# A change to a kernel

A Trainium2 kernel in raw Bass. Each change is traced through the code before it is run; then its result is given, and at the end why.

## The inputs

From the reference program:

~~~python
kernel_name = 'mk_cond_resid_d1_seqx_r4_6250b3'
_drawn_inputs = setup_inputs
def setup_inputs(seed: int=0):
    np.random.seed(seed)
    _w = jnp.asarray
    def _rec_inputs():
        import jax
        import jax.numpy as jnp
        _rk = jax.random.key(seed)
        x = -0.0003929 + 0.9999 * jax.random.normal(jax.random.fold_in(_rk, 1), (8, 256, 256), jnp.float32)
        _lenS = 256 - jax.random.randint(jax.random.fold_in(_rk, 7), (8,), 0, max(1, 256 // 4) + 1, jnp.int32)
        _lenS2 = 256 - jax.random.randint(jax.random.fold_in(_rk, 8), (8,), 0, max(1, 256 // 4) + 1, jnp.int32)
        itok_B_0_7 = jax.random.randint(jax.random.fold_in(_rk, 11), (8,), 0, 8, jnp.int32)
        return (x, itok_B_0_7)
    x, itok_B_0_7 = _rec_inputs()
    def _L0_cond_setup():
        import jax, jax.numpy as jnp
        import numpy as np
        B, S, D, F = (32, 128, 256, 1024)
        R_COMMON, R_DOMAIN, E = (16, 16, 8)
        ALPHA = 2.0
        def _expert_lora(x, expert_ids, Wa, Wb):
            Ab = Wa[expert_ids]
            Bb = Wb[expert_ids]
            low = jnp.einsum('bsd,brd->bsr', x, Ab)
            return ALPHA * jnp.einsum('bsr,bor->bso', low, Bb)
        key = jax.random.key(seed)
        ks = jax.random.split(key, 12)
        sd = lambda k, shape: jax.random.normal(k, shape, dtype=jnp.float32) * (1.0 / np.sqrt(shape[-1]))
        return {'hidden_states': jax.random.normal(ks[0], (B, S, D), dtype=jnp.float32), 'expert_ids': jax.random.randint(ks[1], (B,), 0, E, dtype=jnp.int32), 'wi': sd(ks[2], (F, D)), 'wo': sd(ks[3], (D, F)), 'common_wi_a': sd(ks[4], (R_COMMON, D)), 'common_wi_b': sd(ks[5], (F, R_COMMON)), 'common_wo_a': sd(ks[6], (R_COMMON, F)), 'common_wo_b': sd(ks[7], (D, R_COMMON)), 'experts_wi_a': sd(ks[8], (E, R_DOMAIN, D)), 'experts_wi_b': sd(ks[9], (F, R_DOMAIN)) * jnp.ones((E, 1, 1)) * 0.0 + sd(ks[9], (E, F, R_DOMAIN)), 'experts_wo_a': sd(ks[10], (E, R_DOMAIN, F)), 'experts_wo_b': sd(ks[11], (E, D, R_DOMAIN))}
    _L0_cond_all = _L0_cond_setup()
    _L0_cond_in = {k: v for k, v in _L0_cond_all.items() if k in ('wi', 'wo', 'common_wi_a', 'common_wi_b', 'common_wo_a', 'common_wo_b', 'experts_wi_a', 'experts_wi_b', 'experts_wo_a', 'experts_wo_b')}
    del _L0_cond_all
    return {'x': x, 'itok_B_0_7': itok_B_0_7, 'L0_cond_wi': _L0_cond_in['wi'], 'L0_cond_wo': _L0_cond_in['wo'], 'L0_cond_common_wi_a': _L0_cond_in['common_wi_a'], 'L0_cond_common_wi_b': _L0_cond_in['common_wi_b'], 'L0_cond_common_wo_a': _L0_cond_in['common_wo_a'], 'L0_cond_common_wo_b': _L0_cond_in['common_wo_b'], 'L0_cond_experts_wi_a': _L0_cond_in['experts_wi_a'], 'L0_cond_experts_wi_b': _L0_cond_in['experts_wi_b'], 'L0_cond_experts_wo_a': _L0_cond_in['experts_wo_a'], 'L0_cond_experts_wo_b': _L0_cond_in['experts_wo_b']}
def setup_inputs(seed=0):
    import zlib
    import numpy as np
    out = dict(_drawn_inputs(seed))
    spreads = {}
    factors = {}
    for name, (base, spread) in spreads.items():
        noise = np.random.default_rng([zlib.crc32(name.encode()), seed]).standard_normal(out[name].shape)
        drawn = base * np.exp(spread * noise) if base else spread * noise
        out[name] = jnp.asarray(drawn.astype(out[name].dtype))
    for name, factor in factors.items():
        out[name] = (out[name] * factor).astype(out[name].dtype)
    return out
~~~

## The kernel

This version passes the check below. Parts that the changes do not touch are left out, as marked.

~~~python
from contextlib import ExitStack
import concourse.bass as bass
from concourse import mybir
F32 = mybir.dt.float32
F32R = mybir.dt.float32r
I32 = mybir.dt.int32
ALU = mybir.AluOpType
ACT = mybir.ActivationFunctionType
HI, LO = 0, 1
ALPHA = 2.0
def conditional_ffn(nc, x, ids, wi, wo, c_wi_a, c_wi_b, c_wo_a, c_wo_b, e_wi_a, e_wi_b, e_wo_a, e_wo_b, out):
    P = 128
    B, S, D = x.shape
    F = wi.shape[0]
    E, R, _ = e_wi_a.shape
    KD = D // P
    MF = F // P
    PAIR = 2
    T = PAIR * S
    TT = T // P
    STEPS = B // PAIR
    ER = E * R
    LOW = 4 * R
    KL = 3 * R
    WIN = D + R
    WC = R + D + R
    BANK = 512
    PB = BANK // P
    assert ER == P and T == BANK and STEPS * PAIR == B and 2 * LOW == P and 2 * R == 32
    B_PART, B_LO, LOW_LO = [HI, HI, LO, HI], 2 * R, 0
    BO_PART, BO_LO, TL_LO = [LO, HI, HI], 0, 2 * R
    WIN_AT = [0, R]
    OUT_AT = [R, 0]
    RANK_AT = [0, D]
    xv = x.rearrange("b s d -> (b s) d").rearrange("(q t p) d -> q p t d", p=P, t=TT)
    ov = out.rearrange("b s d -> (b s) d").rearrange("(q t p) d -> q t p d", p=P, t=TT)
    bi_parts = nc.dram_tensor("bi_parts", [2, ER, F], F32, kind="Internal").ap()
    bo_parts = nc.dram_tensor("bo_parts", [2, ER, D], F32, kind="Internal").ap()
    with ExitStack() as ctx:
        def sb(name, shape, dt=F32):
            return ctx.enter_context(nc.sbuf_tensor(name, shape, dt))
        def sem(name):
            return ctx.enter_context(nc.semaphore(name))
        bank_h = [ctx.enter_context(nc.psum_tensor(f"bank_h{i}", [P, BANK], F32)) for i in range(4)]
        bank_o = [ctx.enter_context(nc.psum_tensor(f"bank_o{i}", [P, BANK], F32)) for i in range(2)]
        bank_x = [ctx.enter_context(nc.psum_tensor(f"bank_x{i}", [P, BANK], F32)) for i in range(2)]
        out_bank = [bank_h[0], bank_h[1], bank_o[0], bank_o[1]]
        tl_bank = [bank_h[2], bank_h[3], bank_h[2], bank_h[3]]
        ident = sb("ident", [P, P])
        idt = sb("idt", [1, B], I32)
        wi_nat = sb("wi_nat", [P, MF, D])
        wo_nat = sb("wo_nat", [P, KD, F])
        ai_nat = sb("ai_nat", [ER, D])
        aic_nat = sb("aic_nat", [R, D])
        ao_nat = sb("ao_nat", [ER, F])
        aoc_nat = sb("aoc_nat", [KL, F])
        bi_raw = sb("bi_raw", [P, E, MF * R])
        bi_nat = sb("bi_nat", [P, MF, ER])
        bic_nat = sb("bic_nat", [P, MF, R])
        bo_raw = sb("bo_raw", [P, E, KD * R])
        bo_nat = sb("bo_nat", [P, KD, ER])
        boc_nat = sb("boc_nat", [P, KD, R])
        bi0_raw = sb("bi0_raw", [P, PAIR, MF, R])
        bi0_nat = sb("bi0_nat", [P, PAIR, MF, P])
        bo0_raw = sb("bo0_raw", [P, PAIR, KD, R])
        bo0_nat = sb("bo0_nat", [P, PAIR, KD, KL])
        boc0_nat = sb("boc0_nat", [P, KD, KL])
        wiT = [sb(f"wiT{s}", [P, KD, F], F32R) for s in (HI, LO)]
        aiT = [sb(f"aiT{s}", [P, KD * ER + KD * R], F32R) for s in (HI, LO)]
        aoT = [sb(f"aoT{s}", [P, MF, ER], F32R) for s in (HI, LO)]
        biT = [sb(f"biT{s}", [ER, F], F32R) for s in (HI, LO)]
        boT = [sb(f"boT{s}", [ER, D], F32R) for s in (HI, LO)]
        aoc_stack = sb("aoc_stack", [KL, F], F32R)
        boc_stack = sb("boc_stack", [KL, D], F32R)
        wcat = [sb(f"wcat{s}", [P, MF, WC], F32R) for s in (HI, LO)]
        ai_stack = sb("ai_stack", [P, PAIR, KD, P], F32R)
        bi_stack = sb("bi_stack", [P, PAIR, F], F32R)
# ... lines 78 to 83 left out
        lo_sb = sb("lo_sb", [P, P // R, R])
        lo_stack = [sb(f"lo_stack{i}", [KL, P], F32R) for i in range(2)]
        o_sb = sb("o_sb", [P, TT, D])
        ids_in, x_in = sem("ids_in"), sem("x_in")
        wi_in = [sem(f"wi_in{i}") for i in range(2)]
        wo_in, ai_in, ao_in, bi_in, bo_in = (sem(n) for n in ("wo_in", "ai_in", "ao_in", "bi_in", "bo_in"))
        bi0_in, bo0_in, bic_in, boc_in, aoc_in = (sem(n) for n in ("bi0_in", "bo0_in", "bic_in", "boc_in", "aoc_in"))
        ident_zero, ident_ready = sem("ident_zero"), sem("ident_ready")
        nat_ready = sem("nat_ready")
        wt_done, wt_hi, wt_out = sem("wt_done"), sem("wt_hi"), sem("wt_out")
        aoc_hi, aoc_lo = sem("aoc_hi"), sem("aoc_lo")
        common_ready = sem("common_ready")
        parts_out = sem("parts_out")
        ai_ready, ao_ready = sem("ai_ready"), [sem(f"ao_ready{b}") for b in range(PAIR)]
        bi_loaded, bo_loaded = sem("bi_loaded"), [sem(f"bo_loaded{b}") for b in range(PAIR)]
# ... lines 99 to 104 left out
        fin_done, added, stored = sem("fin_done"), sem("added"), sem("stored")
        def group(name, bank, wait, tiles=(), products=(), hi=(), lo=(), add=()):
            return dict(name=name, bank=bank, wait=wait, tiles=tiles, products=products, hi=hi, lo=lo, add=add)
        def scatter(ap, n, at=0):
            def view(t):
                return t.rearrange("n (p j) -> n j p", j=n)[:, at:at + PB, :]
            return view(ap)
        def g_wi(k, half, bank):
            tiles = [(bank[:, i * P:(i + 1) * P], wi_nat[:, half * PB + i, k * P:(k + 1) * P]) for i in range(PB)]
            to = [wiT[s][:, k, half * BANK:(half + 1) * BANK] for s in (HI, LO)]
            return group(f"wi{k}{half}", bank, [(wi_in[half], 16)], tiles, hi=[(to[HI], bank[:, :], None)],
                         lo=[(to[LO], bank[:, :], to[HI], None)])
        def g_ai(bank):
            n = KD * ER + KD * R
            tiles = [(bank[:, k * ER:(k + 1) * ER], ai_nat[:, k * P:(k + 1) * P]) for k in range(KD)]
            tiles += [(bank[:, KD * ER + k * R:KD * ER + (k + 1) * R], aic_nat[:, k * P:(k + 1) * P]) for k in range(KD)]
            return group("ai", bank, [(ai_in, 32)], tiles, hi=[(aiT[HI][:, :], bank[:, 0:n], None)],
                         lo=[(aiT[LO][:, :], bank[:, 0:n], aiT[HI][:, :], None)])
        def g_bi0(b, half, bank):
            tiles = [(bank[:, i * P:(i + 1) * P], bi0_nat[:, b, half * PB + i, :]) for i in range(PB)]
            def rows(ap, at, n):
                return scatter(ap[at:at + n, b, :], MF, half * PB)
            src = bank[:, :].rearrange("n (j p) -> n j p", p=P)
            return group(f"bi0{b}{half}", bank, [(nat_ready, b + 1)], tiles, hi=[(rows(bi_stack, 0, P), src, None)],
                         lo=[(rows(bi_stack, at, R), src[at:at + R], rows(bi_stack, at, R), None)
                             for at in (B_LO, LOW + B_LO)])
        def columns_pk(ap):
            return ap.rearrange("n (p k) -> n k p", k=KD)
        def g_bo0(bank):
            tiles = [(bank[0:KL, (b * KD + k) * P:(b * KD + k + 1) * P], bo0_nat[:, b, k, :])
                     for b in range(PAIR) for k in range(KD)]
            hi, lo = [], []
            for b in range(PAIR):
                src = bank[0:KL, b * KD * P:(b + 1) * KD * P].rearrange("n (k p) -> n k p", p=P)
                lo_rows = columns_pk(bo_stack[BO_LO:BO_LO + R, b, :])
                hi.append((columns_pk(bo_stack[:, b, :]), src, None))
                lo.append((lo_rows, src[BO_LO:BO_LO + R], lo_rows, None))
            return group("bo0", bank, [(nat_ready, 3)], tiles, hi=hi, lo=lo)
        def g_boc(bank):
            tiles = [(bank[0:KL, k * P:(k + 1) * P], boc0_nat[:, k, :]) for k in range(KD)]
            src = bank[0:KL, 0:KD * P].rearrange("n (k p) -> n k p", p=P)
            lo_rows = columns_pk(boc_stack[BO_LO:BO_LO + R, :])
            return group("boc", bank, [(nat_ready, 3)], tiles, hi=[(columns_pk(boc_stack[:, :]), src, ALPHA)],
                         lo=[(lo_rows, src[BO_LO:BO_LO + R], lo_rows, ALPHA)])
        def g_fold(k, half, bank):
            f = slice(half * BANK, (half + 1) * BANK)
            wait = [(aoc_lo, 1), (wt_out, OUT["boc"])] if (k, half) == (0, 0) else []
            return group(f"fold{k}{half}", bank, wait,
                         products=[(bank[:, :], boc_stack[:, k * P:(k + 1) * P], aoc_stack[:, f])],
                         add=[(wo_nat[:, k, f], bank[:, :])])
        def g_wo(i, bank):
            tiles = [(bank[:, (jj * KD + k) * P:(jj * KD + k + 1) * P], wo_nat[:, k, (2 * i + jj) * P:(2 * i + jj + 1) * P])
                     for jj in range(2) for k in range(KD)]
            to = [wcat[s][:, 2 * i:2 * i + 2, R:R + D] for s in (HI, LO)]
            src = bank[:, :].rearrange("p (j d) -> p j d", d=D)
            return group(f"wo{i}", bank, [(wt_out, OUT["fold11"])] if i == 0 else [], tiles,
                         hi=[(to[HI], src, None)], lo=[(to[LO], src, to[HI], None)])
        def g_ao(half, bank):
            tiles = [(bank[:, i * ER:(i + 1) * ER], ao_nat[:, (half * PB + i) * P:(half * PB + i + 1) * P]) for i in range(PB)]
            to = [aoT[s][:, half * PB:(half + 1) * PB, :] for s in (HI, LO)]
            src = bank[:, :].rearrange("p (j n) -> p j n", n=ER)
            return group(f"ao{half}", bank, [(ao_in, 16)], tiles, hi=[(to[HI], src, None)],
                         lo=[(to[LO], src, to[HI], None)])
        def g_bi(half, bank):
            tiles = [(bank[:, i * P:(i + 1) * P], bi_nat[:, half * PB + i, :]) for i in range(PB)]
            src = bank[:, :].rearrange("n (j p) -> n j p", p=P)
            to = [scatter(biT[s][:, :], MF, half * PB) for s in (HI, LO)]
            return group(f"bi{half}", bank, [(nat_ready, 4)], tiles, hi=[(to[HI], src, None)],
                         lo=[(to[LO], src, to[HI], None)])
        def g_bo(bank):
            tiles = [(bank[:, k * P:(k + 1) * P], bo_nat[:, k, :]) for k in range(KD)]
            src = bank[:, 0:KD * P].rearrange("n (k p) -> n k p", p=P)
            to = [columns_pk(boT[s][:, :]) for s in (HI, LO)]
            return group("bo", bank, [(nat_ready, 5)], tiles, hi=[(to[HI], src, None)],
                         lo=[(to[LO], src, to[HI], None)])
        ORDER = ["wi00", "wi10", "wi01", "wi11", "ai", "bi000", "bi001", "bi010", "bi011", "bo0", "boc",
                 "fold00", "fold01", "fold10", "fold11", "ao0", "ao1", "wo0", "wo1", "wo2", "wo3", "bo", "bi0", "bi1"]
        OUT = {name: n + 1 for n, name in enumerate(ORDER)}
        HIS = {name: n + 1 for n, name in enumerate(x for x in ORDER if not x.startswith("fold"))}
        o0, o1, x0, x1 = bank_o[0], bank_o[1], bank_x[0], bank_x[1]
        G = {g["name"]: g for g in (
# ... lines 186 to 189 left out
        before, last_in = {}, {}
# ... lines 191 to 193 left out
            last_in[key] = name
        FIRST = ["wi00", "wi10", "wi01", "wi11", "ai", ("main", 0), "bi000", "bi001", ("main", 1), ("low",),
                 "bi010", "bi011", ("main", 2), "bo0", "boc", ("main", 3), ("lora", 0), ("lora", 1),
                 "fold00", "fold01", ("main", 4), ("lora", 2), ("lora", 3), "fold10", "fold11",
                 ("main", 5), ("lora", 4), "ao0", "ao1", ("main", 6), ("lora", 5), "wo0", "wo1",
                 ("main", 7), ("lora", 6), "wo2", "wo3", ("lora", 7), "bo", "bi0", "bi1"]
        block = ctx.enter_context(nc.Block())
        @block.sync
        def _(sp):
            sp.dma_start(idt[:, :], ids.rearrange("(o n) -> o n", o=1)).then_inc(ids_in, 16)
            sp.dma_start(wi_nat[:, 0:MF // 2, :], wi.rearrange("(j p) d -> p j d", p=P)[:, 0:MF // 2, :]).then_inc(wi_in[0], 16)
            sp.wait_ge(ids_in, 16)
            first = [sp.value_load(idt[0:1, b:b + 1], min_val=0, max_val=E - 1) for b in range(PAIR)]
            for b in range(PAIR):
                sp.dma_start(bi0_raw[:, b, :, :], e_wi_b[bass.ds(first[b], 1), :, :].rearrange("o (p j) r -> (o p) j r", p=P)
                             ).then_inc(bi0_in, 16)
            sp.dma_start(bic_nat[:, :, :], c_wi_b.rearrange("(p j) r -> p j r", p=P)).then_inc(bic_in, 16)
            for b in range(PAIR):
                sp.dma_start(bo0_raw[:, b, :, :], e_wo_b[bass.ds(first[b], 1), :, :].rearrange("o (p k) r -> (o p) k r", p=P)
                             ).then_inc(bo0_in, 16)
            sp.dma_start(wo_nat[:, :, :], wo.rearrange("(k p) f -> p k f", p=P)).then_inc(wo_in, 16)
            sp.dma_start(bi_raw[:, :, :], e_wi_b.rearrange("e (p j) r -> p e (j r)", p=P)).then_inc(bi_in, 16)
            sp.dma_start(bo_raw[:, :, :], e_wo_b.rearrange("e (p k) r -> p e (k r)", p=P)).then_inc(bo_in, 16)
            def expert_rows(step):
                rows = []
                for b in range(PAIR):
                    e = sp.value_load(idt[0:1, bass.ds(step * PAIR + b, 1)], min_val=0, max_val=E - 1)
                    rows.append(sp.snap(e * R))
                return rows
            def load_bi(rows):
                for b in range(PAIR):
                    for i, s in enumerate(B_PART):
                        sp.dma_start(bi_stack[i * R:(i + 1) * R, b, :].bitcast(F32),
                                     bi_parts[s, bass.ds(rows[b], R), :]).then_inc(bi_loaded, 16)
            def load_bo(rows, b):
                for i, s in enumerate(BO_PART):
                    at = i * R
                    sp.dma_start(bo_stack[at:at + R, b, :].bitcast(F32),
                                 bo_parts[s, bass.ds(rows[b], R), :]).then_inc(bo_loaded[b], 16)
            def store(step, t):
                sp.wait_ge(added, step * TT + t + 1)
                sp.dma_start(ov[step, t] if isinstance(step, int) else ov[bass.ds(step, 1), t, :, :].rearrange("o p d -> (o p) d"),
                             o_sb[:, t, :]).then_inc(stored, 16)
            sp.wait_ge(wt_out, OUT["bo"])
            for s in (HI, LO):
                sp.dma_start(bo_parts[s], boT[s][:, :].bitcast(F32)).then_inc(parts_out, 16)
            sp.wait_ge(wt_out, OUT["bi1"])
            for s in (HI, LO):
                sp.dma_start(bi_parts[s], biT[s][:, :].bitcast(F32)).then_inc(parts_out, 16)
            with sp.Fori(0, STEPS - 1) as q:
                rows = expert_rows(q + 1)
                sp.wait_ge(res_ready, q + 1)
                sp.wait_ge(xt_done, (q + 1) * KD)
                sp.dma_start(x_nat[:, :, :], xv[bass.ds(q + 1, 1), :, :, :].rearrange("o p t d -> (o p) t d")).then_inc(x_in, 16)
                sp.wait_ge(up_done, (q + 1) * MF)
                sp.wait_ge(parts_out, 64)
                load_bi(rows)
                store(q, 0)
                store(q, 1)
                sp.wait_ge(fin_done, q * TT + 2)
                load_bo(rows, 0)
                store(q, 2)
                store(q, 3)
                sp.wait_ge(fin_done, q * TT + 4)
                load_bo(rows, 1)
            for t in range(TT):
                store(STEPS - 1, t)
            sp.wait_ge(stored, STEPS * TT * 16)
        @block.gpsimd
        def _(pool):
            nc.gpsimd.memset(ident[:, :], 0.0).then_inc(ident_zero, 1)
            pool.wait_ge(ident_zero, 1)
            nc.gpsimd.affine_select(out=ident[:, :], in_=ident[:, :], compare_op=ALU.not_equal, fill=1.0, base=0,
                                    pattern=[[-1, P]], channel_multiplier=1).then_inc(ident_ready, 1)
            def spread_ai(b, at, src):
                hi, lo = (src(s).bitcast(F32) for s in (HI, LO))
                nc.gpsimd.tensor_copy(
                    ai_stack[:, b, :, at:at + 3 * R].rearrange("p k (i r) -> p k i r", r=R),
                    hi.unsqueeze(2).broadcast_to([P, KD, 3, R]))
                return nc.gpsimd.tensor_copy(ai_stack[:, b, :, at + 3 * R:at + 4 * R], lo)
            def experts(step):
                return [pool.value_load(idt[0:1, bass.ds(step * PAIR + b, 1)], min_val=0, max_val=E - 1)
                        for b in range(PAIR)]
            def copy_ai(at):
                for b in range(PAIR):
                    last = spread_ai(b, 0, lambda s: aiT[s][:, 0:KD * ER].rearrange("p (k n) -> p k n", k=KD)[
                        :, :, bass.ds(at[b], R)])
                last.then_inc(ai_ready, 1)
            def copy_ao(at, b):
                to = [0, R + D][b]
                for s in (HI, LO):
                    last = nc.gpsimd.tensor_copy(wcat[s][:, :, to:to + R], aoT[s][:, :, bass.ds(at[b], R)].bitcast(F32))
                last.then_inc(ao_ready[b], 1)
            def spread(to, src, blocks):
                return nc.gpsimd.tensor_copy(to.rearrange("p j (i r) -> p j i r", r=R),
                                             src.unsqueeze(2).broadcast_to([P, src.shape[1], blocks, R]))
            def spread_bi0(b):
                spread(bi0_nat[:, b, :, 0:LOW], bi0_raw[:, b, :, :], 4)
                spread(bi0_nat[:, b, :, LOW:P], bic_nat[:, :, :], 4).then_inc(nat_ready, 1)
            pool.wait_ge(bi0_in, 32)
            pool.wait_ge(bic_in, 16)
            spread_bi0(0)
            pool.wait_ge(ids_in, 16)
            pool.wait_ge(wt_out, OUT["ai"])
            for b in range(PAIR):
                last = spread_ai(b, LOW, lambda s: aiT[s][:, KD * ER:].rearrange("p (k n) -> p k n", k=KD))
            last.then_inc(common_ready, 1)
            at = [pool.snap(e * R) for e in experts(0)]
            copy_ai(at)
            spread_bi0(1)
            pool.wait_ge(bo0_in, 32)
            pool.wait_ge(boc_in, 16)
            for b in range(PAIR):
                spread(bo0_nat[:, b, :, :], bo0_raw[:, b, :, :], 3)
            spread(boc0_nat[:, :, :], boc_nat[:, :, :], 3).then_inc(nat_ready, 1)
            pool.wait_ge(bi_in, 16)
            nc.gpsimd.tensor_copy(bi_nat[:, :, :].rearrange("p j (e r) -> p j e r", r=R),
                                  bi_raw[:, :, :].rearrange("p e (j r) -> p j e r", r=R)).then_inc(nat_ready, 1)
            pool.wait_ge(bo_in, 16)
            nc.gpsimd.tensor_copy(bo_nat[:, :, :].rearrange("p k (e r) -> p k e r", r=R),
                                  bo_raw[:, :, :].rearrange("p e (k r) -> p k e r", r=R)).then_inc(nat_ready, 1)
            pool.wait_ge(wt_out, OUT["ao1"])
            for b in range(PAIR):
                copy_ao(at, b)
            with pool.Fori(0, STEPS - 1) as q:
                at = [pool.snap(e * R) for e in experts(q + 1)]
                pool.wait_ge(low_done, q + 1)
                copy_ai(at)
                pool.wait_ge(main_done, q * TT + 2)
                copy_ao(at, 0)
                pool.wait_ge(main_done, q * TT + 4)
                copy_ao(at, 1)
        @block.scalar
        def _(act):
            act.dma_start(x_nat[:, :, :], xv[0]).then_inc(x_in, 16)
            act.dma_start(wi_nat[:, MF // 2:, :], wi.rearrange("(j p) d -> p j d", p=P)[:, MF // 2:, :]).then_inc(wi_in[1], 16)
            act.dma_start(ai_nat[:, :], e_wi_a.rearrange("e r d -> (e r) d")).then_inc(ai_in, 16)
            act.dma_start(aic_nat[:, :], c_wi_a).then_inc(ai_in, 16)
            act.dma_start(boc_nat[:, :, :], c_wo_b.rearrange("(p k) r -> p k r", p=P)).then_inc(boc_in, 16)
            for i in range(3):
                act.dma_start(aoc_nat[i * R:(i + 1) * R, :], c_wo_a).then_inc(aoc_in, 16)
            act.dma_start(ao_nat[:, :], e_wo_a.rearrange("e r f -> (e r) f")).then_inc(ao_in, 16)
            def group_hi(name):
                g = G[name]
                if g["hi"]:
                    act.wait_ge(wt_done, OUT[name])
                    for out_, src, scale in g["hi"]:
                        last = nc.scalar.copy(out_, src) if scale is None else nc.scalar.mul(out_, src, scale)
                    last.then_inc(wt_hi, 1)
            def x_hi(step):
                for k in range(KD):
                    act.wait_ge(xt_done, step * KD + k + 1)
                    nc.scalar.copy(xT[HI][:, k, :], bank_x[k][:, :]).then_inc(xt_hi, 1)
            def lowi_hi(step):
                act.wait_ge(low_done, step + 1)
                nc.scalar.mul(low_stack[:, :], bank_x[0][:, :], ALPHA).then_inc(low_hi, 1)
            def hidden_hi(step, m):
                act.wait_ge(up_done, step * MF + m + 1)
                nc.scalar.activation(hid[HI][:, m, :], bank_h[m % 4][:, :], ACT.Relu).then_inc(hid_hi, 1)
            def low_copy(step, t):
                act.wait_ge(main_done, step * TT + t + 1)
                at = RANK_AT[t // (TT // PAIR)]
                ranks = out_bank[t][:, at:at + R]
                nc.scalar.copy(lo_sb[:, :, :], ranks.unsqueeze(1).broadcast_to([P, P // R, R])).then_inc(lo_copied, 1)
            def tl_part(step, t):
                act.wait_ge(tl_done, step * TT + t + 1)
                nc.scalar.mul(lo_stack[t % 2][:, :], tl_bank[t][0:KL, 0:P], ALPHA).then_inc(tl_hi, 1)
            def down(step, more):
                low_copy(step, 0)
                tl_part(step, 0)
                if more:
                    x_hi(step + 1)
                for t in range(1, TT):
                    low_copy(step, t)
                    tl_part(step, t)
                if more:
                    lowi_hi(step + 1)
            x_hi(0)
            for what in FIRST:
                if isinstance(what, str):
                    group_hi(what)
                    if what == "boc":
                        act.wait_ge(aoc_in, 3 * 16)
                        nc.scalar.copy(aoc_stack[:, :], aoc_nat[:, :]).then_inc(aoc_hi, 1)
                elif what[0] == "low":
                    lowi_hi(0)
                elif what[0] == "lora":
                    hidden_hi(0, what[1])
            with act.Fori(0, STEPS - 1) as q:
                down(q, True)
                for m in range(MF):
                    hidden_hi(q + 1, m)
            down(STEPS - 1, False)
        @block.vector
        def _(dve):
            def lo_part(out_, src, scale, hi):
                op = ALU.max if scale is None else ALU.mult
                return nc.vector.scalar_tensor_tensor(out=out_, in0=src, scalar=0.0 if scale is None else scale,
                                                      in1=hi.bitcast(F32), op0=op, op1=ALU.subtract)
            def group_out(name):
                g = G[name]
                if g["add"]:
                    dve.wait_ge(wt_done, OUT[name])
                    dve.wait_ge(wo_in, 16)
                    for part, src in g["add"]:
                        last = nc.vector.tensor_tensor(part, src, part, ALU.add)
                else:
                    dve.wait_ge(wt_hi, HIS[name])
                    for out_, src, hi, scale in g["lo"]:
                        last = (nc.vector.tensor_tensor(out_, src, hi.bitcast(F32), ALU.subtract) if scale is None
                                else lo_part(out_, src, scale, hi))
                last.then_inc(wt_out, 1)
            def x_lo(step):
                for k in range(KD):
                    dve.wait_ge(xt_hi, step * KD + k + 1)
                    nc.vector.tensor_tensor(xT[LO][:, k, :], bank_x[k][:, :], xT[HI][:, k, :].bitcast(F32),
                                            ALU.subtract).then_inc(xt_lo, 1)
            def keep_x(step):
                dve.wait_ge(x_in, (step + 1) * 16)
                if not isinstance(step, int):
                    dve.wait_ge(added, step * TT)
                nc.vector.tensor_copy(x_res[:, :, :], x_nat[:, :, :]).then_inc(res_ready, 1)
            def lowi_lo(step):
                dve.wait_ge(low_hi, step + 1)
                for at in (LOW_LO, LOW + LOW_LO):
                    rows = low_stack[at:at + R, :]
                    lo_part(rows, bank_x[0][at:at + R, :], ALPHA, rows).then_inc(low_lo, 1)
            def hidden_lo(step, m):
                dve.wait_ge(hid_hi, step * MF + m + 1)
                lo_part(hid[LO][:, m, :], bank_h[m % 4][:, :], None, hid[HI][:, m, :]).then_inc(hid_lo, 1)
            def tl_lo_part(step, t):
                dve.wait_ge(tl_hi, step * TT + t + 1)
                rows = lo_stack[t % 2][TL_LO:KL, :]
                lo_part(rows, tl_bank[t][TL_LO:KL, 0:P], ALPHA, rows).then_inc(tl_lo, 1)
            def add(step, t):
                b = t // (TT // PAIR)
                dve.wait_ge(fin_done, step * TT + t + 1)
                if t == 0:
                    dve.wait_ge(res_ready, step + 1)
                    dve.wait_ge(stored, step * TT * 16)
                nc.vector.tensor_tensor(o_sb[:, t, :], out_bank[t][:, OUT_AT[b]:OUT_AT[b] + D], x_res[:, t, :],
                                        ALU.add).then_inc(added, 1)
            def down(step, more):
                tl_lo_part(step, 0)
                if more:
                    x_lo(step + 1)
                add(step, 0)
                tl_lo_part(step, 1)
                add(step, 1)
                tl_lo_part(step, 2)
                tl_lo_part(step, 3)
                add(step, 2)
                add(step, 3)
                if more:
                    lowi_lo(step + 1)
                    keep_x(step + 1)
            x_lo(0)
            for what in FIRST:
                if isinstance(what, str):
                    group_out(what)
                    if what == "boc":
                        dve.wait_ge(aoc_hi, 1)
                        rows = aoc_stack[TL_LO:KL, :]
                        nc.vector.tensor_tensor(rows, aoc_nat[TL_LO:KL, :], rows.bitcast(F32), ALU.subtract).then_inc(aoc_lo, 1)
                elif what[0] == "low":
                    lowi_lo(0)
                    keep_x(0)
                elif what[0] == "lora":
                    hidden_lo(0, what[1])
            with dve.Fori(0, STEPS - 1) as q:
                down(q, True)
                for m in range(MF):
                    hidden_lo(q + 1, m)
            down(STEPS - 1, False)
        @block.tensor
        def _(pe):
            def run_group(name):
                g = G[name]
                for s, v in g["wait"]:
                    pe.wait_ge(s, v)
                if before[name]:
                    pe.wait_ge(wt_out, OUT[before[name]])
                for dst, src in g["tiles"]:
                    last = nc.tensor.transpose(dst, src, ident[0:src.shape[0], 0:src.shape[0]])
                for dst, lhsT, rhs in g["products"]:
                    last = nc.tensor.matmul(dst, lhsT, rhs, start=True, stop=True)
                last.then_inc(wt_done, 1)
            def transpose_x(step):
                pe.wait_ge(x_in, (step + 1) * 16)
                for k in range(KD):
                    for t in range(TT):
                        last = nc.tensor.transpose(bank_x[k][:, t * P:(t + 1) * P], x_nat[:, t, k * P:(k + 1) * P],
                                                   ident[:, :])
                    last.then_inc(xt_done, 1)
            def low_in(step, b):
                if b == 0:
                    pe.wait_ge(xt_lo, (step + 1) * KD)
                    pe.wait_ge(ai_ready, step + 1)
                cols = slice(b * S, (b + 1) * S)
                for k in range(KD):
                    for s in (HI, LO):
                        last = nc.tensor.matmul(bank_x[0][:, cols], ai_stack[:, b, k, :], xT[s][:, k, cols],
                                                start=(k == 0 and s == HI), stop=(k == KD - 1 and s == LO))
                if b == PAIR - 1:
                    last.then_inc(low_done, 1)
            def up_main(step, m):
                if m >= 4:
                    pe.wait_ge(hid_lo, step * MF + m - 3)
                f = slice(m * P, (m + 1) * P)
                for i, (k, sw, sx) in enumerate((k, sw, sx) for k in range(KD)
                                                for sw, sx in ((HI, HI), (HI, LO), (LO, HI))):
                    nc.tensor.matmul(bank_h[m % 4][:, :], wiT[sw][:, k, f], xT[sx][:, k, :], start=(i == 0), stop=False)
            def up_lora(step, m):
                if m == 0:
                    pe.wait_ge(low_lo, (step + 1) * 2)
                    if isinstance(step, int):
                        pe.wait_ge(wt_out, OUT["bi011"])
                    else:
                        pe.wait_ge(bi_loaded, step * PAIR * 4 * 16)
                for b in range(PAIR):
                    cols = slice(b * S, (b + 1) * S)
                    last = nc.tensor.matmul(bank_h[m % 4][:, cols], bi_stack[:, b, m * P:(m + 1) * P],
                                            low_stack[:, cols], start=False, stop=(b == PAIR - 1))
                last.then_inc(up_done, 1)
            def up(step):
                for m in range(MF + 1):
                    if m < MF:
                        up_main(step, m)
                    if m > 0:
                        up_lora(step, m - 1)
            def first_up():
                for what in FIRST:
# ... lines 526 to 531 left out
                    elif what[0] == "low":
                        pe.wait_ge(common_ready, 1)
                        low_in(0, 0)
                        low_in(0, 1)
                    elif what[0] == "lora":
                        up_lora(0, what[1])
                    else:
                        m = what[1]
                        if m == 0:
                            pe.wait_ge(xt_lo, KD)
                            pe.wait_ge(wt_out, OUT["wi10"])
                        if m == 2:
                            pe.wait_ge(wt_out, OUT["wi11"])
# ... lines 545 to 563 left out
            def turn_low(step, t):
                pe.wait_ge(lo_copied, step * TT + t + 1)
                if t < 2:
                    pe.wait_ge(hid_lo, step * MF + 7 + t)
                nc.tensor.transpose(tl_bank[t][:, 0:P], lo_sb[:, :, :].rearrange("p i r -> p (i r)"),
                                    ident[:, :]).then_inc(tl_done, 1)
            def fin(step, t):
                b = t // (TT // PAIR)
                pe.wait_ge(tl_lo, step * TT + t + 1)
                if t % (TT // PAIR) == 0:
                    pe.wait_ge(bo_loaded[b], step * 3 * 16)
                nc.tensor.matmul(out_bank[t][:, OUT_AT[b]:OUT_AT[b] + D], lo_stack[t % 2][:, :], bo_stack[:, b, :],
                                 start=False, stop=True, skip_group_check=True).then_inc(fin_done, 1)
            def down(step, more):
                main(step, 0)
                main(step, 1)
                turn_low(step, 0)
                if more:
                    transpose_x(step + 1)
                main(step, 2)
                fin(step, 0)
                turn_low(step, 1)
                main(step, 3)
                fin(step, 1)
                turn_low(step, 2)
                if more:
                    low_in(step + 1, 0)
                turn_low(step, 3)
                fin(step, 2)
                if more:
                    low_in(step + 1, 1)
                fin(step, 3)
# ... lines 596 to 603 left out
_INS = ["x", "itok_B_0_7", "L0_cond_wi", "L0_cond_wo", "L0_cond_common_wi_a", "L0_cond_common_wi_b",
        "L0_cond_common_wo_a", "L0_cond_common_wo_b", "L0_cond_experts_wi_a", "L0_cond_experts_wi_b",
        "L0_cond_experts_wo_a", "L0_cond_experts_wo_b"]
def kernel(**inputs):
# ... lines 608 to 612 left out
    for name in _INS:
        a = np.ascontiguousarray(inputs[name])
        arrays[f"in_{name}"] = a
        args.append(nc.dram_tensor(f"in_{name}", a.shape, mybir.dt.from_np(a.dtype), kind="ExternalInput").ap())
    args.append(nc.dram_tensor("out_0", inputs["x"].shape, F32, kind="ExternalOutput").ap())
# ... lines 618 to 621 left out
~~~

## The check

Each version is built for the chip and then run in the instruction-level simulator with its race detector on. The run must end, and the outputs must be finite and agree with the reference within bounds. A version can fail by a data race, a semaphore race, a deadlock, NaN or inf, wrong values, a read of memory that it has not written, or a refusal by the build. The simulator fills memory that was never written with NaN and refuses most reads of bytes that still belong to an earlier tile. The race detector takes semaphore waits and drains, with what follows from them, as order. Queue order serves between TensorE's matmuls and transposes, except in the row-tile case below; on another engine it does not order a compute instruction's write after an earlier compute instruction's read, whatever the distance. It also counts as data races, when nothing orders them, two engines on one PSUM bank and 32-partition quadrant, reads included; two matmuls from different row tiles of one tiling mode into one bank and quadrant; and two Pool instructions in which different Q7 cores both read or both write the same 16 partitions, the cores being counted from each operand's start partition. A wait on an engine's compute instruction covers its earlier compute instructions. Most reads of SBUF or PSUM bytes last written under another tensor's name are refused, padding included.

## Change 1, to the kernel above

~~~diff
--- before.py
+++ after.py
@@ -47,6 +47,7 @@
         out_bank = [bank_h[0], bank_h[1], bank_o[0], bank_o[1]]
         tl_bank = [bank_h[2], bank_h[3], bank_h[2], bank_h[3]]
         ident = sb("ident", [P, P])
+        warm = sb("warm", [P, 2])
         idt = sb("idt", [1, B], I32)
         wi_nat = sb("wi_nat", [P, MF, D])
         wo_nat = sb("wo_nat", [P, KD, F])
@@ -87,9 +88,11 @@
         ids_in, x_in = sem("ids_in"), sem("x_in")
         wi_in = [sem(f"wi_in{i}") for i in range(2)]
         wo_in, ai_in, ao_in, bi_in, bo_in = (sem(n) for n in ("wo_in", "ai_in", "ao_in", "bi_in", "bo_in"))
-        bi0_in, bo0_in, bic_in, boc_in, aoc_in = (sem(n) for n in ("bi0_in", "bo0_in", "bic_in", "boc_in", "aoc_in"))
+        bi0_in = [sem(f"bi0_in{b}") for b in range(PAIR)]
+        bo0_in, bic_in, boc_in, aoc_in = (sem(n) for n in ("bo0_in", "bic_in", "boc_in", "aoc_in"))
         ident_zero, ident_ready = sem("ident_zero"), sem("ident_ready")
-        nat_ready = sem("nat_ready")
+        nat_ready, bi0_expert, bi0_common = sem("nat_ready"), sem("bi0_expert"), sem("bi0_common")
+        warm_ready = sem("warm_ready")
         wt_done, wt_hi, wt_out = sem("wt_done"), sem("wt_hi"), sem("wt_out")
         aoc_hi, aoc_lo = sem("aoc_hi"), sem("aoc_lo")
         common_ready = sem("common_ready")
@@ -125,7 +128,7 @@
             def rows(ap, at, n):
                 return scatter(ap[at:at + n, b, :], MF, half * PB)
             src = bank[:, :].rearrange("n (j p) -> n j p", p=P)
-            return group(f"bi0{b}{half}", bank, [(nat_ready, b + 1)], tiles, hi=[(rows(bi_stack, 0, P), src, None)],
+            return group(f"bi0{b}{half}", bank, [(bi0_expert, b + 1), (bi0_common, b + 1)], tiles, hi=[(rows(bi_stack, 0, P), src, None)],
                          lo=[(rows(bi_stack, at, R), src[at:at + R], rows(bi_stack, at, R), None)
                              for at in (B_LO, LOW + B_LO)])
         def columns_pk(ap):
@@ -139,12 +142,12 @@
                 lo_rows = columns_pk(bo_stack[BO_LO:BO_LO + R, b, :])
                 hi.append((columns_pk(bo_stack[:, b, :]), src, None))
                 lo.append((lo_rows, src[BO_LO:BO_LO + R], lo_rows, None))
-            return group("bo0", bank, [(nat_ready, 3)], tiles, hi=hi, lo=lo)
+            return group("bo0", bank, [(nat_ready, 1)], tiles, hi=hi, lo=lo)
         def g_boc(bank):
             tiles = [(bank[0:KL, k * P:(k + 1) * P], boc0_nat[:, k, :]) for k in range(KD)]
             src = bank[0:KL, 0:KD * P].rearrange("n (k p) -> n k p", p=P)
             lo_rows = columns_pk(boc_stack[BO_LO:BO_LO + R, :])
-            return group("boc", bank, [(nat_ready, 3)], tiles, hi=[(columns_pk(boc_stack[:, :]), src, ALPHA)],
+            return group("boc", bank, [(nat_ready, 1)], tiles, hi=[(columns_pk(boc_stack[:, :]), src, ALPHA)],
                          lo=[(lo_rows, src[BO_LO:BO_LO + R], lo_rows, ALPHA)])
         def g_fold(k, half, bank):
             f = slice(half * BANK, (half + 1) * BANK)
@@ -169,13 +172,13 @@
             tiles = [(bank[:, i * P:(i + 1) * P], bi_nat[:, half * PB + i, :]) for i in range(PB)]
             src = bank[:, :].rearrange("n (j p) -> n j p", p=P)
             to = [scatter(biT[s][:, :], MF, half * PB) for s in (HI, LO)]
-            return group(f"bi{half}", bank, [(nat_ready, 4)], tiles, hi=[(to[HI], src, None)],
+            return group(f"bi{half}", bank, [(nat_ready, 2)], tiles, hi=[(to[HI], src, None)],
                          lo=[(to[LO], src, to[HI], None)])
         def g_bo(bank):
             tiles = [(bank[:, k * P:(k + 1) * P], bo_nat[:, k, :]) for k in range(KD)]
             src = bank[:, 0:KD * P].rearrange("n (k p) -> n k p", p=P)
             to = [columns_pk(boT[s][:, :]) for s in (HI, LO)]
-            return group("bo", bank, [(nat_ready, 5)], tiles, hi=[(to[HI], src, None)],
+            return group("bo", bank, [(nat_ready, 3)], tiles, hi=[(to[HI], src, None)],
                          lo=[(to[LO], src, to[HI], None)])
         ORDER = ["wi00", "wi10", "wi01", "wi11", "ai", "bi000", "bi001", "bi010", "bi011", "bo0", "boc",
                  "fold00", "fold01", "fold10", "fold11", "ao0", "ao1", "wo0", "wo1", "wo2", "wo3", "bo", "bi0", "bi1"]
@@ -197,6 +200,12 @@
                  "fold00", "fold01", ("main", 4), ("lora", 2), ("lora", 3), "fold10", "fold11",
                  ("main", 5), ("lora", 4), "ao0", "ao1", ("main", 6), ("lora", 5), "wo0", "wo1",
                  ("main", 7), ("lora", 6), "wo2", "wo3", ("lora", 7), "bo", "bi0", "bi1"]
+        def spread(copy, to, src, blocks):
+            return copy(to.rearrange("p j (i r) -> p j i r", r=R), src.unsqueeze(2).broadcast_to([P, src.shape[1], blocks, R]))
+        def spread_ai(copy, b, at, src):
+            hi, lo = (src(s).bitcast(F32) for s in (HI, LO))
+            spread(copy, ai_stack[:, b, :, at:at + 3 * R], hi, 3)
+            return copy(ai_stack[:, b, :, at + 3 * R:at + 4 * R], lo)
         block = ctx.enter_context(nc.Block())
         @block.sync
         def _(sp):
@@ -204,14 +213,20 @@
             sp.dma_start(wi_nat[:, 0:MF // 2, :], wi.rearrange("(j p) d -> p j d", p=P)[:, 0:MF // 2, :]).then_inc(wi_in[0], 16)
             sp.wait_ge(ids_in, 16)
             first = [sp.value_load(idt[0:1, b:b + 1], min_val=0, max_val=E - 1) for b in range(PAIR)]
+            sp.dma_start(ai_nat[:, :], e_wi_a.rearrange("e r d -> (e r) d")).then_inc(ai_in, 16)
+            sp.dma_start(aic_nat[:, :], c_wi_a).then_inc(ai_in, 16)
+            sp.dma_start(bic_nat[:, :, :], c_wi_b.rearrange("(p j) r -> p j r", p=P)).then_inc(bic_in, 16)
             for b in range(PAIR):
                 sp.dma_start(bi0_raw[:, b, :, :], e_wi_b[bass.ds(first[b], 1), :, :].rearrange("o (p j) r -> (o p) j r", p=P)
-                             ).then_inc(bi0_in, 16)
-            sp.dma_start(bic_nat[:, :, :], c_wi_b.rearrange("(p j) r -> p j r", p=P)).then_inc(bic_in, 16)
+                             ).then_inc(bi0_in[b], 16)
             for b in range(PAIR):
                 sp.dma_start(bo0_raw[:, b, :, :], e_wo_b[bass.ds(first[b], 1), :, :].rearrange("o (p k) r -> (o p) k r", p=P)
                              ).then_inc(bo0_in, 16)
+            sp.dma_start(boc_nat[:, :, :], c_wo_b.rearrange("(p k) r -> p k r", p=P)).then_inc(boc_in, 16)
+            for i in range(3):
+                sp.dma_start(aoc_nat[i * R:(i + 1) * R, :], c_wo_a).then_inc(aoc_in, 16)
             sp.dma_start(wo_nat[:, :, :], wo.rearrange("(k p) f -> p k f", p=P)).then_inc(wo_in, 16)
+            sp.dma_start(ao_nat[:, :], e_wo_a.rearrange("e r f -> (e r) f")).then_inc(ao_in, 16)
             sp.dma_start(bi_raw[:, :, :], e_wi_b.rearrange("e (p j) r -> p e (j r)", p=P)).then_inc(bi_in, 16)
             sp.dma_start(bo_raw[:, :, :], e_wo_b.rearrange("e (p k) r -> p e (k r)", p=P)).then_inc(bo_in, 16)
             def expert_rows(step):
@@ -234,12 +249,6 @@
                 sp.wait_ge(added, step * TT + t + 1)
                 sp.dma_start(ov[step, t] if isinstance(step, int) else ov[bass.ds(step, 1), t, :, :].rearrange("o p d -> (o p) d"),
                              o_sb[:, t, :]).then_inc(stored, 16)
-            sp.wait_ge(wt_out, OUT["bo"])
-            for s in (HI, LO):
-                sp.dma_start(bo_parts[s], boT[s][:, :].bitcast(F32)).then_inc(parts_out, 16)
-            sp.wait_ge(wt_out, OUT["bi1"])
-            for s in (HI, LO):
-                sp.dma_start(bi_parts[s], biT[s][:, :].bitcast(F32)).then_inc(parts_out, 16)
             with sp.Fori(0, STEPS - 1) as q:
                 rows = expert_rows(q + 1)
                 sp.wait_ge(res_ready, q + 1)
@@ -261,22 +270,17 @@
             sp.wait_ge(stored, STEPS * TT * 16)
         @block.gpsimd
         def _(pool):
+            nc.gpsimd.memset(warm[:, :], 0.0).then_inc(warm_ready, 1)
             nc.gpsimd.memset(ident[:, :], 0.0).then_inc(ident_zero, 1)
             pool.wait_ge(ident_zero, 1)
             nc.gpsimd.affine_select(out=ident[:, :], in_=ident[:, :], compare_op=ALU.not_equal, fill=1.0, base=0,
                                     pattern=[[-1, P]], channel_multiplier=1).then_inc(ident_ready, 1)
-            def spread_ai(b, at, src):
-                hi, lo = (src(s).bitcast(F32) for s in (HI, LO))
-                nc.gpsimd.tensor_copy(
-                    ai_stack[:, b, :, at:at + 3 * R].rearrange("p k (i r) -> p k i r", r=R),
-                    hi.unsqueeze(2).broadcast_to([P, KD, 3, R]))
-                return nc.gpsimd.tensor_copy(ai_stack[:, b, :, at + 3 * R:at + 4 * R], lo)
             def experts(step):
                 return [pool.value_load(idt[0:1, bass.ds(step * PAIR + b, 1)], min_val=0, max_val=E - 1)
                         for b in range(PAIR)]
             def copy_ai(at):
                 for b in range(PAIR):
-                    last = spread_ai(b, 0, lambda s: aiT[s][:, 0:KD * ER].rearrange("p (k n) -> p k n", k=KD)[
+                    last = spread_ai(nc.gpsimd.tensor_copy, b, 0, lambda s: aiT[s][:, 0:KD * ER].rearrange("p (k n) -> p k n", k=KD)[
                         :, :, bass.ds(at[b], R)])
                 last.then_inc(ai_ready, 1)
             def copy_ao(at, b):
@@ -284,28 +288,18 @@
                 for s in (HI, LO):
                     last = nc.gpsimd.tensor_copy(wcat[s][:, :, to:to + R], aoT[s][:, :, bass.ds(at[b], R)].bitcast(F32))
                 last.then_inc(ao_ready[b], 1)
-            def spread(to, src, blocks):
-                return nc.gpsimd.tensor_copy(to.rearrange("p j (i r) -> p j i r", r=R),
-                                             src.unsqueeze(2).broadcast_to([P, src.shape[1], blocks, R]))
-            def spread_bi0(b):
-                spread(bi0_nat[:, b, :, 0:LOW], bi0_raw[:, b, :, :], 4)
-                spread(bi0_nat[:, b, :, LOW:P], bic_nat[:, :, :], 4).then_inc(nat_ready, 1)
-            pool.wait_ge(bi0_in, 32)
-            pool.wait_ge(bic_in, 16)
-            spread_bi0(0)
+            for b in range(1):
+                pool.wait_ge(bi0_in[b], 16)
+                spread(nc.gpsimd.tensor_copy, bi0_nat[:, b, :, 0:LOW], bi0_raw[:, b, :, :], 4).then_inc(bi0_expert, 1)
             pool.wait_ge(ids_in, 16)
+            at = [pool.snap(e * R) for e in experts(0)]
             pool.wait_ge(wt_out, OUT["ai"])
-            for b in range(PAIR):
-                last = spread_ai(b, LOW, lambda s: aiT[s][:, KD * ER:].rearrange("p (k n) -> p k n", k=KD))
-            last.then_inc(common_ready, 1)
-            at = [pool.snap(e * R) for e in experts(0)]
             copy_ai(at)
-            spread_bi0(1)
             pool.wait_ge(bo0_in, 32)
             pool.wait_ge(boc_in, 16)
             for b in range(PAIR):
-                spread(bo0_nat[:, b, :, :], bo0_raw[:, b, :, :], 3)
-            spread(boc0_nat[:, :, :], boc_nat[:, :, :], 3).then_inc(nat_ready, 1)
+                spread(nc.gpsimd.tensor_copy, bo0_nat[:, b, :, :], bo0_raw[:, b, :, :], 3)
+            spread(nc.gpsimd.tensor_copy, boc0_nat[:, :, :], boc_nat[:, :, :], 3).then_inc(nat_ready, 1)
             pool.wait_ge(bi_in, 16)
             nc.gpsimd.tensor_copy(bi_nat[:, :, :].rearrange("p j (e r) -> p j e r", r=R),
                                   bi_raw[:, :, :].rearrange("p e (j r) -> p j e r", r=R)).then_inc(nat_ready, 1)
@@ -327,12 +321,8 @@
         def _(act):
             act.dma_start(x_nat[:, :, :], xv[0]).then_inc(x_in, 16)
             act.dma_start(wi_nat[:, MF // 2:, :], wi.rearrange("(j p) d -> p j d", p=P)[:, MF // 2:, :]).then_inc(wi_in[1], 16)
-            act.dma_start(ai_nat[:, :], e_wi_a.rearrange("e r d -> (e r) d")).then_inc(ai_in, 16)
-            act.dma_start(aic_nat[:, :], c_wi_a).then_inc(ai_in, 16)
-            act.dma_start(boc_nat[:, :, :], c_wo_b.rearrange("(p k) r -> p k r", p=P)).then_inc(boc_in, 16)
-            for i in range(3):
-                act.dma_start(aoc_nat[i * R:(i + 1) * R, :], c_wo_a).then_inc(aoc_in, 16)
-            act.dma_start(ao_nat[:, :], e_wo_a.rearrange("e r f -> (e r) f")).then_inc(ao_in, 16)
+            act.wait_ge(warm_ready, 1)
+            nc.scalar.copy(warm[:, 1:2], warm[:, 0:1])
             def group_hi(name):
                 g = G[name]
                 if g["hi"]:
@@ -372,6 +362,14 @@
             for what in FIRST:
                 if isinstance(what, str):
                     group_hi(what)
+                    if what == "ai":
+                        act.wait_ge(wt_out, OUT["ai"])
+                        for b in range(PAIR):
+                            last = spread_ai(nc.scalar.copy, b, LOW,
+                                             lambda s: aiT[s][:, KD * ER:].rearrange("p (k n) -> p k n", k=KD))
+                        last.then_inc(common_ready, 1)
+                        act.wait_ge(bi0_in[1], 16)
+                        spread(nc.scalar.copy, bi0_nat[:, 1, :, 0:LOW], bi0_raw[:, 1, :, :], 4).then_inc(bi0_expert, 1)
                     if what == "boc":
                         act.wait_ge(aoc_in, 3 * 16)
                         nc.scalar.copy(aoc_stack[:, :], aoc_nat[:, :]).then_inc(aoc_hi, 1)
@@ -379,6 +377,12 @@
                     lowi_hi(0)
                 elif what[0] == "lora":
                     hidden_hi(0, what[1])
+            act.wait_ge(wt_out, OUT["bo"])
+            for s in (HI, LO):
+                act.dma_start(bo_parts[s], boT[s][:, :].bitcast(F32)).then_inc(parts_out, 16)
+            act.wait_ge(wt_out, OUT["bi1"])
+            for s in (HI, LO):
+                act.dma_start(bi_parts[s], biT[s][:, :].bitcast(F32)).then_inc(parts_out, 16)
             with act.Fori(0, STEPS - 1) as q:
                 down(q, True)
                 for m in range(MF):
@@ -451,15 +455,20 @@
             for what in FIRST:
                 if isinstance(what, str):
                     group_out(what)
+                    if what == "wi11":
+                        dve.wait_ge(bic_in, 16)
+                        for b in range(PAIR):
+                            spread(nc.vector.tensor_copy, bi0_nat[:, b, :, LOW:P], bic_nat[:, :, :], 4).then_inc(bi0_common, 1)
                     if what == "boc":
                         dve.wait_ge(aoc_hi, 1)
                         rows = aoc_stack[TL_LO:KL, :]
                         nc.vector.tensor_tensor(rows, aoc_nat[TL_LO:KL, :], rows.bitcast(F32), ALU.subtract).then_inc(aoc_lo, 1)
                 elif what[0] == "low":
                     lowi_lo(0)
-                    keep_x(0)
                 elif what[0] == "lora":
                     hidden_lo(0, what[1])
+                    if what[1] == 3:
+                        keep_x(0)
             with dve.Fori(0, STEPS - 1) as q:
                 down(q, True)
                 for m in range(MF):
~~~

### Trace

1. Hunks in order.
   - New SBUF tensor `warm` [P, 2], F32.
   - `bi0_in` becomes a list of two semaphores. `bi0_expert`, `bi0_common` and `warm_ready` are new.
   - `g_bi0` waits `(bi0_expert, b + 1), (bi0_common, b + 1)` in place of `nat_ready`.
   - The `nat_ready` thresholds drop: bo0 and boc 3 to 1, bi 4 to 2, bo 5 to 3.
   - `spread` and `spread_ai` become shared helpers that take a copy function.
   - The SP queue gains loads of ai_nat, aic_nat, boc_nat, aoc_nat and ao_nat, and loses the stores to `bi_parts` and `bo_parts`.
   - Pool gains the `warm` memset, spreads only expert 0 of `bi0_nat`, and loses the common `ai_stack` columns and the second `bi0_nat` slot.
   - ACT loses those loads, and gains the `warm` copy, the common `ai_stack` spread, the `bi0_nat` slot 1 expert spread and the parts stores.
   - DVE gains the common halves of `bi0_nat` after "wi11", and `keep_x(0)` moves to after ("lora", 3).

2. `warm`. Pool issues `memset(warm[:, :], 0.0).then_inc(warm_ready, 1)`. ACT waits `warm_ready` >= 1, then copies column 0 to column 1. The write of column 1 follows the memset through the wait, and the source was written under the same name. The growth is 8 bytes per partition. This closes at `act.wait_ge(warm_ready, 1)`.

3. Do the split `bi0_in` semaphores match their waits? SP increments `bi0_in[0]` and `bi0_in[1]` by 16 once each. Pool waits `bi0_in[0]` >= 16 and ACT waits `bi0_in[1]` >= 16. Each wait needs the full count of one DMA, which the Trainium skill (DMA: Bandwidth & Descriptors) gives as the point where all data has landed. Closed.

4. `nat_ready`. Its remaining increments are all on Pool: after the `boc0_nat` spread (1), after `bi_nat` (2), after `bo_nat` (3). The bo0 and boc groups wait 1, and the `bo0_nat` spreads precede that increment on the same engine. The bi groups wait 2 and bo waits 3. The counts agree with the two removed increments, and one engine makes them all.

5. `bi0_common`. DVE, after "wi11", waits `bic_in` >= 16 and runs b = 0 then b = 1, with `.then_inc(bi0_common, 1)` on each. Value 1 means slot 0 and value 2 means slot 1, both from one in-order engine. The columns LOW:P are disjoint from the expert columns 0:LOW. Closed by the single producer.

6. `bi0_expert`. Which increment meets which wait? Pool does
   `spread(nc.gpsimd.tensor_copy, bi0_nat[:, b, :, 0:LOW], ...).then_inc(bi0_expert, 1)` with b = 0, after `pool.wait_ge(bi0_in[b], 16)`.
   ACT does
   `spread(nc.scalar.copy, bi0_nat[:, 1, :, 0:LOW], ...).then_inc(bi0_expert, 1)` after `act.wait_ge(wt_out, OUT["ai"])`, that is 5, and `act.wait_ge(bi0_in[1], 16)`.
   PE for bi000 and bi001 waits `bi0_expert` >= 1, meaning slot 0. For bi010 and bi011 it waits >= 2.
   The counter does not say which slot arrived: ACT's increment also brings it from 0 to 1.

7. Does anything order Pool's increment before ACT's? Candidates are taken one at a time.
   - `wt_out` = 5 comes from DVE after the wi and ai groups. Those rest on `wi_nat`, `ai_nat`, `aic_nat` and `ident`. Pool's `ident_ready` increment stands before its `bi0_nat` spread, so at most Pool's earlier work is covered.
   - The DVE wait on `bic_in` is a DMA count and has no link to Pool's spread.
   - The two `bi0_raw` DMAs are both issued from SP with b = 0 first. `bi0_in[1]` reaching 16 says nothing about Pool having copied.
   - `ai_ready` comes from `copy_ai`, which follows the spread on Pool. Its reader is `low_in` on PE, which sits after bi000 and bi001 in `FIRST`, and ACT's increment does not depend on it.
   - `common_ready` is raised by ACT itself.
   No edge exists. A legal schedule has Pool held up before its spread while ACT finishes slot 1. PE then passes >= 1 and transposes `bi0_nat[:, 0, ...]` with its expert columns unwritten. In the likely timing Pool is early, because its chain is one DMA and one copy while ACT's passes through five transposed groups. The values then come out right, but the wait can still be met by either of two unordered increments.

8. The other moved work. ACT's `spread_ai` writes `ai_stack` columns 64 to 127 and Pool's `copy_ai` writes 0 to 63, so the bytes are disjoint. Both read `aiT` after `wt_out` >= 5. PE waits `common_ready` and `ai_ready` before `low_in`. ACT's source for LO is DVE's output, covered by the same wait. HI is ACT's own output, and DVE's `wt_hi` wait precedes `wt_out` 5. The operands are SBUF F32 views with partition plus three free dims, of the same kind as in `low_copy`.

9. Could the new waits on ACT deadlock? ACT stands at `wt_out` >= 5 after `group_hi("ai")`. DVE reaches `group_out("ai")` after the `bic_in` DMA, and PE's ai group runs before its bi000 wait. That DMA is issued on SP with only `ids_in` ahead of it. PE's run_group loop is partly left out; the printed groups show no cycle. Nothing in DVE's path to `wt_out` 5 needs ACT's later work.

10. The parts stores on ACT. They wait `wt_out` for bo (22) and bi1 (24) before the stores. SP still waits `parts_out` >= 64, the full four DMAs, before `load_bi`. ACT has finished its `FIRST` list by then, so DVE is not blocked. Closed at `sp.wait_ge(parts_out, 64)`.

11. `keep_x(0)` now sits after ("lora", 3). It waits `x_in` >= 16, and SP refills `x_nat` only after `res_ready` >= 1. `add(0, 0)` waits `res_ready` >= 1. The later position only delays the refill. Closed.

12. DMA counts of the moved loads. `ai_in` still totals 32 and is waited at 32; `aoc_in` totals 48 and is waited at 48; `boc_in` and `ao_in` total 16. Each wait takes the full total, so moving the issuing queue leaves them sound.

13. Weighing. The one fault is `bi0_expert`: two engines, Pool and ACT, raise one counter with no order between them, and PE's threshold 1 can be met by the wrong one. The missing order is there on every schedule, whatever the simulated timing. The unordered read of `bi0_nat` slot 0 is its consequence, so a data race report is the second possibility. Values and termination look sound in the likely timing. The forecast is a semaphore race on `bi0_expert`.

Verdict before the run: it fails with a semaphore race (chance of passing: 5 in 100).

### Result

The version failed with a semaphore race.

~~~text
SemaphoreRace: Activation (I-427) increments semaphore 118:bi0_expert from 1 to 2 and is not ordered after PE (I-832)'s wait for it >= 1, which can be met by Pool (I-258) (incremented it to 1) and also by this update: on hardware the wait may pass after either.
~~~

## Trying a fix

Steps 6 and 7 found this fault. I-258 is Pool's slot 0 spread, I-427 is ACT's slot 1 spread, and I-832 is PE's wait for `bi0_expert` >= 1, which only slot 0 should satisfy. The repair gives each slot its own semaphore, so neither engine has to wait for the other.

~~~diff
--- before.py
+++ after.py
@@ -92,5 +92,6 @@
         bo0_in, bic_in, boc_in, aoc_in = (sem(n) for n in ("bo0_in", "bic_in", "boc_in", "aoc_in"))
         ident_zero, ident_ready = sem("ident_zero"), sem("ident_ready")
-        nat_ready, bi0_expert, bi0_common = sem("nat_ready"), sem("bi0_expert"), sem("bi0_common")
+        nat_ready, bi0_common = sem("nat_ready"), sem("bi0_common")
+        bi0_expert = [sem(f"bi0_expert{b}") for b in range(PAIR)]
         warm_ready = sem("warm_ready")
         wt_done, wt_hi, wt_out = sem("wt_done"), sem("wt_hi"), sem("wt_out")
@@ -129,5 +130,5 @@
                 return scatter(ap[at:at + n, b, :], MF, half * PB)
             src = bank[:, :].rearrange("n (j p) -> n j p", p=P)
-            return group(f"bi0{b}{half}", bank, [(bi0_expert, b + 1), (bi0_common, b + 1)], tiles, hi=[(rows(bi_stack, 0, P), src, None)],
+            return group(f"bi0{b}{half}", bank, [(bi0_expert[b], 1), (bi0_common, b + 1)], tiles, hi=[(rows(bi_stack, 0, P), src, None)],
                          lo=[(rows(bi_stack, at, R), src[at:at + R], rows(bi_stack, at, R), None)
                              for at in (B_LO, LOW + B_LO)])
@@ -291,5 +292,5 @@
             for b in range(1):
                 pool.wait_ge(bi0_in[b], 16)
-                spread(nc.gpsimd.tensor_copy, bi0_nat[:, b, :, 0:LOW], bi0_raw[:, b, :, :], 4).then_inc(bi0_expert, 1)
+                spread(nc.gpsimd.tensor_copy, bi0_nat[:, b, :, 0:LOW], bi0_raw[:, b, :, :], 4).then_inc(bi0_expert[b], 1)
             pool.wait_ge(ids_in, 16)
             at = [pool.snap(e * R) for e in experts(0)]
@@ -370,5 +371,5 @@
                         last.then_inc(common_ready, 1)
                         act.wait_ge(bi0_in[1], 16)
-                        spread(nc.scalar.copy, bi0_nat[:, 1, :, 0:LOW], bi0_raw[:, 1, :, :], 4).then_inc(bi0_expert, 1)
+                        spread(nc.scalar.copy, bi0_nat[:, 1, :, 0:LOW], bi0_raw[:, 1, :, :], 4).then_inc(bi0_expert[1], 1)
                     if what == "boc":
                         act.wait_ge(aoc_in, 3 * 16)
~~~

Each `bi0_expert` semaphore now has one producer and one increment, so bi000 and bi001 can pass only after Pool's spread, and bi010 and bi011 only after ACT's. `bi0_common` keeps one producer, DVE, and needs no change. One semaphore is added, and no wait forms a cycle in the printed code. The remaining risk is a second fault hidden by this one, most likely around left-out lines; a pass is expected. Chance of passing: 88 in 100.

The patched version passed the check.

The run confirms that the one-producer waits satisfy the check; the patched version was not run on a chip. The patch cures the fault, because a wait for slot 0 can now be met by Pool's copy alone. It orders neither engine behind the other and gives up no part of the change, at the price of one more semaphore.

## Why change 1 failed

For a wait for at least a count, an uncounted increment is safe if ordered after the wait or after the increments counted; the message finds ACT's increment not ordered after PE's wait, and step 7 finds nothing that orders it after Pool's increment. Before the change Pool alone raised `nat_ready`, in slot order. A chip could meet the fault: engines synchronize only through semaphores (the Trainium skill, Trainium Architecture), so with Pool late PE could transpose unwritten columns of `bi0_nat` slot 0.

The trace in hindsight. The forecast before the first run was right for the right cause: step 6 found the two producers and step 7 decided it by finding no edge between them. Recounted: OUT["ai"] is 5, bo 22, bi1 24; `nat_ready` runs 1, 2, 3; `ai_in` totals 32, `aoc_in` 48, `parts_out` 64. Step 8's last sentence is false: `low_copy` reads PSUM and its views have two free dims, the last copy of `spread_ai` has two as well, and `ai_stack` is F32R; the forecast did not rest on it. Step 9's freedom from a cycle rested partly on left-out PE lines; the patched version keeps that order and its run ended, which settles the doubt in the simulator. The data race ranked second in step 13 was not reported; it has the same missing order as its source, and the per-slot semaphores make that order unnecessary.

To carry over. When work that fed one counter is split between two engines, check for every intermediate threshold whether the other engine's increment can reach it first; if that increment is ordered neither after the wait nor after the increments that the wait counts, add such an order or give each producer its own semaphore.
